# A change to a kernel

A Trainium2 kernel in raw Bass. Each change is traced through the code before it is run; then its result is given, and at the end why.

## The inputs

From the reference program:

~~~python
kernel_name = 'mk_adaln_ffn_d2_seqx_r4_f29fa9'
~~~

The reference program's inputs, by name, type and shape:

~~~text
x: float32 [8, 256, 1024]
condB_thresholds: float32 [8]
condB_deltas: float32 [8]
condB_zeropoints: float32 [8]
itok_B_0_2: int32 [8]
L0_ffn_router_w: float32 [4, 1024]
L0_ffn_A: float32 [4, 16, 1024]
L0_ffn_B: float32 [4, 1024, 16]
L1_cond_W: float32 [1024, 1024]
L1_cond_lora_A: float32 [5, 1024, 32]
L1_cond_lora_B_w: float32 [1024, 32]
L1_ffn_gate: float32 [8, 16]
L1_ffn_kernel: float32 [1024, 1024]
L1_ffn_bias: float32 [1024]
L1_ffn_lora_A: float32 [16, 32, 1024]
L1_ffn_lora_B: float32 [16, 1024, 32]
L1_ffn_lora_A_shared: float32 [32, 1024]
L1_ffn_lora_B_shared: float32 [1024, 32]
~~~

## The kernel

This version passes the check below.

~~~python
import numpy as np
import concourse.bass as bass
from concourse import mybir
F32 = mybir.dt.float32
F32R = mybir.dt.float32r
I16 = mybir.dt.int16
I32 = mybir.dt.int32
U8 = mybir.dt.uint8
ALU = mybir.AluOpType
ACT = mybir.ActivationFunctionType
AX = mybir.AxisListType.X
P = 128
BATCH = 8
TOK = 256
TT = TOK // P
D = 1024
KT = D // P
G = 8
E, R0 = 4, 16
ER = E * R0
RT = ER + E
R = 32
NL = 16
RG = P // NL
NG = R // RG
LAB = 5
HALF = D // 2
HALVES = 2
STEPS = HALVES * KT
BG = P // R
LEVELS = 63.0
TOP_K = 2.0
ZSLOTS = 3
LORA0 = 4.0
LORA1 = 0.5
def build(nc, a, out_t, itok):
    arena = [(nc.sbuf_base + 31) // 32 * 32]
    def place(name, shape, dt, at=None, after=0):
        size = int(np.prod(shape[1:])) * mybir.dt.size(dt)
        size = (size + 31) // 32 * 32
        if at is None:
            at = arena[0]
            arena[0] += size
        t = nc.alloc_sbuf_tensor_at(name, shape, dt, offset=at + after)
        return t[:], at
    p_hi, _ = place("p_hi", [P, HALVES, KT, HALF], F32R)
    p_lo, p_lo_at = place("p_lo", [P, HALVES, KT, HALF], F32R)
    p_hi_at = p_lo_at - HALVES * KT * HALF * 4
    half_bytes = KT * HALF * 4
    val, _ = place("val", [P, 3, KT, TOK], F32)
    absx, _ = place("absx", [P, KT, TOK], F32)
    level, _ = place("level", [P, 2, KT, TOK], I16)
    inside, _ = place("inside", [P, 2, KT, TOK], U8)
    xq, _ = place("xq", [P, 2, KT, TOK], F32)
    xbuf, xbuf_at = place("xbuf", [P, 2, KT, TOK], F32)
    x_hi, x_hi_at = place("x_hi", [P, 2, KT, TOK], F32R)
    x_lo, x_lo_at = place("x_lo", [P, 2, KT, TOK], F32R)
    ub, ub_at = place("ub", [P, 2, KT, 2 * R], F32)
    tb, tb_at = place("tb", [P, 2, D], F32)
    uall, _ = place("uall", [P, BATCH, KT, R], F32)
    ra, _ = place("ra", [P, KT, RT], F32)
    bet, bet_at = place("bet", [P, KT, 2 * ER], F32)
    mg, _ = place("mg", [P, TT, 2 * ER], F32)
    zt, zt_at = place("zt", [P, ZSLOTS, TOK], F32)
    ident, _ = place("ident", [P, P], F32R)
    bias, _ = place("bias", [P, KT], F32)
    par, _ = place("par", [P, 3, G], F32)
    thr, _ = place("thr", [P, G], F32)
    inv, _ = place("inv", [P, G], F32)
    shift, _ = place("shift", [P, G], F32)
    unshift, _ = place("unshift", [P, G], F32)
    width, _ = place("width", [P, G], F32)
    before, _ = place("before", [P, TT, E, E], F32)
    lg, _ = place("lg", [P, TT, E], F32)
    beats, _ = place("beats", [P, TT, E, E], F32)
    ties, _ = place("ties", [P, TT, E, E], F32)
    rank, _ = place("rank", [P, TT, E], F32)
    best, _ = place("best", [P, TT], F32)
    gap, _ = place("gap", [P, TT, E], F32)
    expo, _ = place("expo", [P, TT, E], F32)
    gates, _ = place("gates", [P, TT, E], F32)
    total, _ = place("total", [P, TT], F32)
    itok_sb, _ = place("itok_sb", [1, BATCH], I32)
    gate_rep, _ = place("gate_rep", [P, BATCH], F32)
    gsel, _ = place("gsel", [P, RG], F32)
    gmix, _ = place("gmix", [P, RG, BATCH], F32)
    la, _ = place("la", [P, NG, D], F32, p_hi_at)
    lb, _ = place("lb", [P, NG, D], F32, p_lo_at)
    kst, _ = place("kst", [P, KT, HALF], F32, p_hi_at, half_bytes)
    aefft, _ = place("aefft", [P, KT, BATCH * R], F32, p_lo_at, half_bytes)
    alt, _ = place("alt", [P, BATCH // BG, D], F32, p_lo_at, half_bytes + KT * BATCH * R * 4)
    kp_hi, _ = place("kp_hi", [P, KT, HALF], F32R, x_hi_at)
    kp_lo, _ = place("kp_lo", [P, KT, HALF], F32R, x_lo_at)
    w_bytes = KT * P * 4
    w_hi = [place(f"w_hi{i}", [P, KT, P], F32R, xbuf_at, 2 * i * w_bytes)[0] for i in range(2)]
    w_lo = [place(f"w_lo{i}", [P, KT, P], F32R, xbuf_at, (2 * i + 1) * w_bytes)[0] for i in range(2)]
    wst = [place(f"wst{i}", [P, KT, P], F32, at)[0] for i, at in enumerate((ub_at, bet_at))]
    ident_raw, _ = place("ident_raw", [P, P], F32, zt_at)
    tst, _ = place("tst", [P, 2, D], F32, tb_at)
    bw, bw_at = place("bw", [P, KT, P], F32)
    bu, _ = place("bu", [P, 2, 2 * R], F32, bw_at)
    cbd, _ = place("cbd", [P, BATCH // BG, P], F32, zt_at, TOK * 4)
    bdmask, _ = place("bdmask", [P, P], F32, zt_at, P * 4)
    bet_hi, _ = place("bet_hi", [P, KT, 2 * ER], F32R, xbuf_at, KT * TOK * 4)
    bet_lo, _ = place("bet_lo", [P, KT, 2 * ER], F32R, xbuf_at, KT * TOK * 4 + KT * 2 * ER * 4)
    assert arena[0] <= nc.sbuf_usable_end, (arena[0], nc.sbuf_usable_end)
    t_dram = nc.dram_tensor("t_dram", (R, BATCH, D), F32).ap()
    bank = [nc.alloc_psum_tensor(f"bank{i}", [P, HALF], F32)[:] for i in range(8)]
    obank, sbank = bank[0:4], bank[4:6]
    zbank, midbank = bank[6], bank[7]
    misc, cbank = zbank, midbank
    mgbank = midbank[:, HALF // 2:HALF]
    sem = nc.alloc_semaphore
    consts_in, lora_in, lb_in, shared_in, bw_in, itok_in, alt_in, ra_in = (
        sem(n) for n in ("consts_in", "lora_in", "lb_in", "shared_in", "bw_in", "itok_in", "alt_in", "ra_in"))
    xq_in = [sem("xq_in0"), sem("xq_in1")]
    k_in, w_in, bet_in = sem("k_in"), [sem("w_in0"), sem("w_in1")], sem("bet_in")
    par_in = sem("par_in")
    xbuf_in = [sem("xbuf_in0"), sem("xbuf_in1")]
    ub_in = [sem("ub_in0"), sem("ub_in1")]
    tb_in = [sem("tb_in0"), sem("tb_in1")]
    t_stored, v_moved = [sem("t_stored0"), sem("t_stored1")], sem("v_moved")
    out_stored = [sem("out_stored0"), sem("out_stored1")]
    ident_made = sem("ident_made")
    tables, table_step, gmix_made = sem("tables"), sem("table_step"), sem("gmix_made")
    afull, afree, tfull = sem("afull"), sem("afree"), sem("tfull")
    cfull, cbd_made = sem("cfull"), sem("cbd_made")
    vfull, v_made = sem("vfull"), sem("v_made")
    t_made = sem("t_made")
    kfull, k_sum, kp_hi_made, kp_lo_made = sem("kfull"), sem("k_sum"), sem("kp_hi_made"), sem("kp_lo_made")
    w_hi_made, w_lo_made = sem("w_hi_made"), sem("w_lo_made")
    ufull, u_made = sem("ufull"), sem("u_made")
    ofull, p_hi_made, ofree = sem("ofull"), sem("p_hi_made"), sem("ofree")
    abs_made, levels_made, raised = sem("abs_made"), sem("levels_made"), sem("raised")
    valued, masked, merged, q_made = sem("valued"), sem("masked"), sem("merged"), sem("q_made")
    mid_made, gate_step, gap_made, exp_made = sem("mid_made"), sem("gate_step"), sem("gap_made"), sem("exp_made")
    gates_made = sem("gates_made")
    mg_made, mgt_full, mgt_made = sem("mg_made"), sem("mgt_full"), sem("mgt_made")
    x_hi_made, x_lo_made = sem("x_hi_made"), sem("x_lo_made")
    bet_hi_made, bet_lo_made, bpfull, bp_made = sem("bet_hi_made"), sem("bet_lo_made"), sem("bpfull"), sem("bp_made")
    mg_zeroed = sem("mg_zeroed")
    bufull, bu_made = sem("bufull"), sem("bu_made")
    zfull, zt_made = sem("zfull"), sem("zt_made")
    XPARTS = 2
    XK = KT // XPARTS
    RING = len(obank)
    N_CONST = 6
    AHEAD = 10
    TAKEN = [2, 1, 2, 2, 1, 2, 2, 1, 2, 1, 0, 1, 1, 1, 0, 1, 2]
    ORDER = [(c, g) for c in range(BATCH) for g in range(G)]
    SLOTS = STEPS + BATCH * KT
    LAST = STEPS + (BATCH - 1) * KT - 2
    rest, room = len(ORDER) - AHEAD - sum(TAKEN), LAST + 1 - len(TAKEN)
    TAKEN += [(i + 1) * rest // room - i * rest // room for i in range(room)]
    TAKEN += [0] * (SLOTS - len(TAKEN))
    starts = [AHEAD + sum(TAKEN[:i]) for i in range(SLOTS + 1)]
    GROUPS = [ORDER[starts[i]:starts[i + 1]] for i in range(SLOTS)] + [[]]
    DONE = [max([-1] + [i for i in range(SLOTS) if (c, G - 1) in GROUPS[i]]) for c in range(BATCH)]
    MID = {d + 1: c for c, d in enumerate(DONE)}
    GATE = {d + 2: c for c, d in enumerate(DONE)}
    TURN = {d + 3: c for c, d in enumerate(DONE)}
    OUT = {d + 4 if c < ZSLOTS else max(d + 4, STEPS + (c - ZSLOTS + 1) * KT): c for c, d in enumerate(DONE)}
    XAT, ZAT = (3, 5), 5
    CLOSE = [0] * (BATCH - 1) + [3]
    def slot(b, j):
        return STEPS + b * KT + j
    def acc(c):
        return c % 2
    def turn(c, g):
        return acc(c) if g == 0 else 2 if g % 2 else 1 - acc(c)
    x_v = a["xt"].rearrange("(k p) t -> p k t", p=P)
    out_v = out_t.rearrange("(k p) t -> p k t", p=P)
    w_v = a["w"].rearrange("(o p) (i c) -> i p o c", p=P, c=P)
    k_v = a["k"].rearrange("(o p) (h c) -> h p o c", p=P, c=HALF)
    with nc.allow_non_contiguous_dma(reason="rows of 1 KB and small constants"), nc.Block() as block:
        @block.gpsimd
        def _(pool):
            for c in range(BATCH):
                if c >= 2:
                    pool.wait_ge(levels_made, (c - 1) * G)
                    pool.wait_ge(abs_made, c - 1)
                pool.dma_start(xq[:, c % 2], x_v[:, :, c * TOK:(c + 1) * TOK]).then_inc(xq_in[c % 2], 16)
        @block.sync
        def _(sp):
            sp.dma_start(par, a["par"]).then_inc(par_in, 16)
            sp.dma_start(tst[2 * R:3 * R, 0], a["as"]).then_inc(shared_in, 16)
            sp.dma_start(tst[2 * R:3 * R, 1], a["bst"]).then_inc(shared_in, 16)
            for dst, name in ((gate_rep, "gate_rep"), (gsel, "gsel"), (bdmask, "bdmask"), (ident_raw, "ident"),
                              (before, "before"), (bias, "bias")):
                sp.dma_start(dst, a[name]).then_inc(consts_in, 16)
            sp.dma_start(kst, k_v[0]).then_inc(k_in, 16)
            sp.dma_start(la, a["la"]).then_inc(lora_in, 16)
            sp.dma_start(itok_sb, itok).then_inc(itok_in, 16)
            sp.dma_start(bw, a["bw"]).then_inc(bw_in, 16)
            sp.dma_start(wst[0], w_v[0]).then_inc(w_in[0], 16)
            sp.dma_start(ra, a["ra"]).then_inc(ra_in, 16)
            sp.dma_start(lb, a["lb"]).then_inc(lb_in, 16)
            sp.wait_ge(itok_in, 16)
            label = [sp.value_load(itok_sb[0:1, b:b + 1], min_val=0, max_val=LAB - 1) for b in range(BATCH)]
            for b in range(BATCH):
                sp.dma_start(alt[b % BG * R:(b % BG + 1) * R, b // BG],
                             a["alt"][bass.ds(label[b], 1)].rearrange("o r i -> (o r) i")).then_inc(alt_in, 16)
            sp.dma_start(wst[1], w_v[1]).then_inc(w_in[1], 16)
            sp.wait_ge(kp_hi_made, KT)
            sp.wait_ge(kp_lo_made, KT)
            sp.wait_ge(vfull, 1)
            sp.dma_start(kst, k_v[1]).then_inc(k_in, 16)
            for g in range(NG):
                sp.wait_ge(t_made, 2 * (g + 1))
                sp.dma_start(t_dram[g * RG:(g + 1) * RG].rearrange("r b d -> (r b) d"), tst[0:2 * R, g % 2]).then_inc(t_stored[g % 2], 16)
            def adapters(b):
                s = b % 2
                sp.dma_start(ub[:, s, :, 0:R], uall[:, b]).then_inc(ub_in[s], 16)
                sp.dma_start(ub[:, s, :, R:2 * R], a["al"][bass.ds(label[b], 1)].rearrange("o p k r -> p (o k) r")).then_inc(ub_in[s], 16)
            def rows(b):
                sp.dma_start(tb[0:R, b % 2], t_dram[:, b]).then_inc(tb_in[b % 2], 16)
            for n in range(2, STEPS):
                sp.wait_ge(w_hi_made, n - 1)
                sp.wait_ge(w_lo_made, n - 1)
                sp.wait_ge(ufull, min(n - 1, KT))
                sp.dma_start(wst[n % 2], w_v[n % KT]).then_inc(w_in[n % 2], 16)
                if n == KT + 2:
                    for s in range(2):
                        sp.wait_ge(t_stored[s], 16 * NG // 2)
                    sp.wait_ge(kfull, HALVES * KT)
                    sp.wait_ge(v_made, HALVES)
                    for s in range(2):
                        sp.dma_start(tb[R:2 * R, s], tst[3 * R:4 * R, 0]).then_inc(v_moved, 16)
                        rows(s)
            sp.wait_ge(u_made, KT)
            for b in range(2):
                if b == 0:
                    sp.wait_ge(w_hi_made, STEPS - 1)
                    sp.wait_ge(w_lo_made, STEPS - 1)
                adapters(b)
            sp.wait_ge(w_hi_made, STEPS)
            sp.wait_ge(w_lo_made, STEPS)
            sp.dma_start(bet, a["bet"]).then_inc(bet_in, 16)
            sp.wait_ge(ofull, STEPS - 1)
            sp.dma_start(xbuf[:, 0], x_v[:, :, 0:TOK]).then_inc(xbuf_in[0], 16)
            sp.wait_ge(bpfull, HALVES)
            sp.dma_start(xbuf[:, 1], x_v[:, :, TOK:2 * TOK]).then_inc(xbuf_in[1], 16)
            for b in range(BATCH):
                for h in range(HALVES):
                    sp.wait_ge(ofree, STEPS + b * KT + (h + 1) * KT // 2)
                    half = slice(h * KT // 2, (h + 1) * KT // 2)
                    sp.dma_start(out_v[:, half, b * TOK:(b + 1) * TOK], xbuf[:, b % 2, half]).then_inc(out_stored[h], 16)
                    if b + 2 < BATCH:
                        if h == 0:
                            sp.wait_ge(zfull, b + 1)
                            adapters(b + 2)
                        else:
                            rows(b + 2)
                        sp.wait_ge(out_stored[h], 16 * (b + 1))
                        sp.dma_start(xbuf[:, b % 2, half], x_v[:, half, (b + 2) * TOK:(b + 3) * TOK]).then_inc(xbuf_in[b % 2], 16)
            for h in range(HALVES):
                sp.wait_ge(out_stored[h], 16 * BATCH)
        @block.scalar
        def _(act):
            def magnitude(c):
                if c:
                    act.wait_ge(q_made, c)
                nc.scalar.activation(absx, xq[:, c % 2], ACT.Abs).then_inc(abs_made, 1)
            def levels(c, g):
                if g == 0:
                    act.wait_ge(xq_in[c % 2], 16 * (c // 2 + 1))
                if c * G + g >= 2:
                    act.wait_ge(raised, c * G + g - 1)
                nc.scalar.activation(level[:, g % 2], xq[:, c % 2], ACT.Copy, scale=inv[:, g:g + 1]).then_inc(levels_made, 1)
            def raise_levels(c, g):
                act.wait_ge(levels_made, c * G + g + 1)
                if c and g == 2:
                    act.wait_ge(mid_made, c)
                elif g >= 3:
                    act.wait_ge(merged, c * (G - 1) + g - 2)
                elif c and g == 1:
                    act.wait_ge(merged, c * (G - 1))
                elif c and g == 0:
                    act.wait_ge(merged, c * (G - 1) - 1)
                nc.scalar.activation(val[:, turn(c, g)], level[:, g % 2], ACT.Relu, bias=shift[:, g:g + 1],
                                     scale=par[:, 1, g:g + 1]).then_inc(raised, 1)
            def quant(c, g):
                if c == 0 and g == 0:
                    levels(0, 0)
                    magnitude(0)
                if c and g == 1:
                    magnitude(c)
                if g + 1 < G:
                    levels(c, g + 1)
                elif c + 1 < BATCH:
                    levels(c + 1, 0)
                raise_levels(c, g)
            def weight_hi(n):
                act.wait_ge(w_in[n % 2], 16 * (n // 2 + 1))
                if n >= 2:
                    act.wait_ge(ofull, n - 1)
                nc.scalar.activation(w_hi[n % 2], wst[n % 2], ACT.Copy).then_inc(w_hi_made, 1)
            def kp_split(h):
                for o in range(KT):
                    act.wait_ge(k_sum, h * KT + o + 1)
                    if h == 1 and o == 0:
                        act.wait_ge(ofull, KT)
                    nc.scalar.activation(kp_hi[:, o], kst[:, o], ACT.Copy).then_inc(kp_hi_made, 1)
            def v_rows(h):
                act.wait_ge(vfull, h + 1)
                nc.scalar.activation(tst[3 * R:4 * R, 0, h * HALF:(h + 1) * HALF], misc[3 * R:4 * R], ACT.Copy,
                                     scale=LORA1).then_inc(v_made, 1)
            def gate_exp(c):
                act.wait_ge(gap_made, c + 1)
                nc.scalar.activation(expo, gap, ACT.Exp).then_inc(exp_made, 1)
            def gated_out(c):
                act.wait_ge(mgt_full, c + 1)
                if c >= ZSLOTS:
                    act.wait_ge(ofull, STEPS + (c - ZSLOTS + 1) * KT)
                nc.scalar.activation(zt[2 * R:P, c % ZSLOTS], mgbank[ER:2 * ER, 0:TOK], ACT.Copy).then_inc(mgt_made, 1)
            def gated_steps(k):
                if k in OUT:
                    gated_out(OUT[k])
                if k in GATE:
                    gate_exp(GATE[k])
            def x_part(c, p):
                act.wait_ge(xbuf_in[c % 2], 16 + 32 * (c // 2))
                act.wait_ge(ofull, STEPS + max(c - 1, 0) * KT)
                part = slice(p * XK, (p + 1) * XK)
                nc.scalar.activation(x_hi[:, c % 2, part], xbuf[:, c % 2, part], ACT.Copy).then_inc(x_hi_made, 1)
            def bu_out(c):
                act.wait_ge(bufull, c + 1)
                if c >= 2:
                    act.wait_ge(zfull, c - 1)
                nc.scalar.activation(bu[2 * R:P, c % 2], zbank[ER:2 * ER, TOK:TOK + 2 * R], ACT.Copy).then_inc(bu_made, 1)
            def bp_out(s):
                for h in range(HALVES):
                    act.wait_ge(bpfull, h + 1)
                    act.wait_ge(v_moved, 32)
                    nc.scalar.activation(tb[2 * R:P, s, h * HALF:(h + 1) * HALF], sbank[h][ER:2 * ER], ACT.Copy).then_inc(bp_made, 1)
            def rows_out(n):
                g, h = divmod(n, HALVES)
                act.wait_ge(tfull, n + 1)
                if g >= 2 and h == 0:
                    act.wait_ge(t_stored[g % 2], 16 * (g // 2))
                nc.scalar.activation(tst[0:2 * R, g % 2, h * HALF:(h + 1) * HALF], obank[n % RING][0:2 * R],
                                     ACT.Copy).then_inc(t_made, 1)
            act.wait_ge(tables, 1)
            quant(*ORDER[0])
            quant(*ORDER[1])
            kp_split(0)
            weight_hi(0)
            act.wait_ge(consts_in, 16 * N_CONST)
            nc.scalar.activation(ident, ident_raw, ACT.Copy).then_inc(ident_made, 1)
            quant(*ORDER[2])
            for m in range(KT // 2):
                act.wait_ge(afull, m + 1)
                for i in range(2):
                    last = nc.scalar.activation(
                        aefft[:, 2 * m + i].rearrange("p (b g r) -> p b g r", b=BATCH, g=NG),
                        obank[m][:, i * BATCH * R:(i + 1) * BATCH * R].rearrange("p (g r b) -> p b g r", g=NG, b=BATCH), ACT.Copy)
                last.then_inc(afree, 1)
                if m % 2:
                    quant(*ORDER[3 + m // 2])
            quant(*ORDER[5])
            for n in range(NG * HALVES):
                rows_out(n)
                if n % 2:
                    quant(*ORDER[6 + n // 2])
            v_rows(0)
            for c, g in GROUPS[0]:
                quant(c, g)
            def p_out(n):
                act.wait_ge(ofull, n + 1)
                h, i = divmod(n, KT)
                nc.scalar.activation(p_hi[:, h, i], obank[n % RING], ACT.Copy).then_inc(p_hi_made, 1)
            for n in range(STEPS):
                if n == KT:
                    kp_split(1)
                if n + 1 < STEPS:
                    weight_hi(n + 1)
                if n < KT:
                    act.wait_ge(ufull, n + 1)
                    nc.scalar.activation(uall[:, :, n], sbank[n % 2][:, 0:BATCH * R].rearrange("p (b r) -> p b r", b=BATCH),
                                         ACT.Copy).then_inc(u_made, 1)
                if n:
                    p_out(n - 1)
                if n == KT:
                    v_rows(1)
                for c, g in GROUPS[n + 1]:
                    quant(c, g)
                gated_steps(n)
            act.wait_ge(ofull, STEPS)
            act.wait_ge(bet_in, 16)
            nc.scalar.activation(bet_hi, bet, ACT.Copy).then_inc(bet_hi_made, 1)
            p_out(STEPS - 1)
            bu_out(0)
            for p in range(XPARTS):
                x_part(0, p)
            bp_out(0)
            def takes(b, j):
                closed = [[], list(range(CLOSE[b] + 1))] + [[m] for m in range(CLOSE[b] + 1, KT)]
                closed = [[]] * CLOSE[b] + closed
                return closed[j] if j + 1 < KT else closed[KT - 1] + closed[KT]
            for b in range(BATCH):
                for j in range(KT):
                    if j == CLOSE[b]:
                        act.wait_ge(zfull, b + 1)
                        if b >= ZSLOTS:
                            act.wait_ge(ofull, STEPS + (b - ZSLOTS + 1) * KT)
                        nc.scalar.activation(zt[0:2 * R, b % ZSLOTS], zbank[0:2 * R, 0:TOK], ACT.Copy).then_inc(zt_made, 1)
                    if b == 0 and j == 1:
                        bp_out(1)
                    for c, g in GROUPS[slot(b, j) + 1]:
                        quant(c, g)
                    for m in takes(b, j):
                        act.wait_ge(ofull, STEPS + b * KT + m + 1)
                        nc.scalar.activation(xbuf[:, b % 2, m], obank[m % RING][:, 0:TOK], ACT.Identity,
                                             bias=bias[:, m:m + 1]).then_inc(ofree, 1)
                    gated_steps(slot(b, j))
                    if b + 1 < BATCH and j in XAT:
                        x_part(b + 1, XAT.index(j))
                    if b + 1 < BATCH and j == ZAT:
                        bu_out(b + 1)
        @block.vector
        def _(dve):
            def value(c, g):
                dve.wait_ge(raised, c * G + g + 1)
                v = val[:, turn(c, g)]
                nc.vector.tensor_scalar(v, v, width[:, g:g + 1], unshift[:, g:g + 1], ALU.min, ALU.add).then_inc(valued, 1)
            def mask(c, g):
                if g == 1:
                    dve.wait_ge(abs_made, c + 1)
                    if c:
                        dve.wait_ge(merged, c * (G - 1))
                elif g >= 3:
                    dve.wait_ge(merged, c * (G - 1) + g - 2)
                nc.vector.tensor_scalar(inside[:, g % 2], absx, thr[:, g - 1:g], None, ALU.is_le).then_inc(masked, 1)
            def merge(c, g):
                dve.wait_ge(valued, c * G + g + 1)
                dve.wait_ge(masked, c * (G - 1) + g)
                if g >= 2:
                    dve.wait_ge(merged, c * (G - 1) + g - 1)
                nc.vector.copy_predicated(val[:, acc(c)], inside[:, g % 2], val[:, turn(c, g)]).then_inc(merged, 1)
            def finish(c):
                dve.wait_ge(merged, (c + 1) * (G - 1))
                nc.vector.scalar_tensor_tensor(val[:, acc(c)], absx, thr[:, G - 1:G], val[:, acc(c)],
                                               ALU.is_gt, ALU.mult).then_inc(q_made, 1)
            def quant(c, g):
                value(c, g)
                if g == 1:
                    mask(c, 1)
                if g and g + 1 < G:
                    mask(c, g + 1)
                if g:
                    merge(c, g)
                if g + 1 == G:
                    finish(c)
            def weight_lo(n):
                dve.wait_ge(w_hi_made, n + 1)
                if n >= 2:
                    dve.wait_ge(ofull, n - 1)
                nc.vector.tensor_tensor(w_lo[n % 2], wst[n % 2], w_hi[n % 2].bitcast(F32), ALU.subtract).then_inc(w_lo_made, 1)
            def k_add(h, o):
                dve.wait_ge(k_in, 16 * (h + 1))
                dve.wait_ge(kfull, h * KT + o + 1)
                update = zbank if h else sbank[o % 2]
                nc.vector.tensor_tensor(kst[:, o], update, kst[:, o], ALU.add).then_inc(k_sum, 1)
            def kp_lo_part(h):
                for o in range(KT):
                    dve.wait_ge(kp_hi_made, h * KT + o + 1)
                    nc.vector.tensor_tensor(kp_lo[:, o], kst[:, o], kp_hi[:, o].bitcast(F32), ALU.subtract).then_inc(kp_lo_made, 1)
            dve.wait_ge(par_in, 16)
            nc.vector.max(thr, par[:, 0])
            nc.vector.reciprocal(inv, par[:, 1])
            nc.vector.tensor_scalar(width, par[:, 1], LEVELS, None, ALU.mult)
            nc.vector.tensor_tensor(shift, par[:, 1], par[:, 2], ALU.mult).then_inc(table_step, 1)
            dve.wait_ge(table_step, 1)
            nc.vector.tensor_scalar(unshift, shift, -1.0, None, ALU.mult).then_inc(tables, 1)
            dve.wait_ge(consts_in, 16 * N_CONST)
            nc.vector.tensor_tensor(gmix, gate_rep.unsqueeze(1).to_broadcast([P, RG, BATCH]),
                                    gsel.unsqueeze(2).to_broadcast([P, RG, BATCH]), ALU.mult).then_inc(gmix_made, 1)
            nc.vector.memset(mg[:, :, 0:ER], 0.0).then_inc(mg_zeroed, 1)
            GATE_STEPS = 10
            def gate(c):
                done = [0]
                def then(ins):
                    done[0] += 1
                    ins.then_inc(gate_step, 1)
                    dve.wait_ge(gate_step, c * GATE_STEPS + done[0])
                mid = midbank[:, 0:TT * RT].rearrange("p (t m) -> p t m", t=TT)
                dve.wait_ge(mid_made, c + 1)
                then(nc.vector.tensor_copy(lg, mid[:, :, ER:RT]))
                then(nc.vector.reduce_max(best, lg, AX))
                nc.vector.tensor_tensor(gap, lg, best.unsqueeze(2).to_broadcast([P, TT, E]), ALU.subtract).then_inc(gap_made, 1)
                mine = lg.unsqueeze(3).to_broadcast([P, TT, E, E])
                other = lg.unsqueeze(2).to_broadcast([P, TT, E, E])
                then(nc.vector.tensor_tensor(ties, other, mine, ALU.is_equal))
                then(nc.vector.tensor_tensor(ties, ties, before, ALU.mult))
                then(nc.vector.tensor_tensor(beats, other, mine, ALU.is_gt))
                then(nc.vector.tensor_tensor(beats, beats, ties, ALU.add))
                then(nc.vector.reduce_sum(rank, beats, AX))
                dve.wait_ge(exp_made, c + 1)
                then(nc.vector.scalar_tensor_tensor(gates, rank, TOP_K, expo, ALU.is_lt, ALU.mult))
                then(nc.vector.reduce_sum(total, gates, AX))
                then(nc.vector.reciprocal(total, total))
                nc.vector.scalar_tensor_tensor(gates, gates, LORA0, total.unsqueeze(2).to_broadcast([P, TT, E]),
                                               ALU.mult, ALU.mult).then_inc(gates_made, 1)
                dve.wait_ge(gates_made, c + 1)
                nc.vector.tensor_tensor(mg[:, :, ER:2 * ER].rearrange("p t (e r) -> p t e r", e=E), mid[:, :, 0:ER].rearrange("p t (e r) -> p t e r", e=E),
                                        gates.unsqueeze(3).to_broadcast([P, TT, E, R0]), ALU.mult).then_inc(mg_made, 1)
            def x_part(c, p):
                dve.wait_ge(x_hi_made, c * XPARTS + p + 1)
                part = slice(p * XK, (p + 1) * XK)
                nc.vector.tensor_tensor(x_lo[:, c % 2, part], xbuf[:, c % 2, part], x_hi[:, c % 2, part].bitcast(F32),
                                        ALU.subtract).then_inc(x_lo_made, 1)
            quant(*ORDER[0])
            for o in range(KT):
                k_add(0, o)
            kp_lo_part(0)
            weight_lo(0)
            for i in range(1, 6):
                quant(*ORDER[i])
            dve.wait_ge(cfull, 1)
            for q in range(BATCH // BG):
                last = nc.vector.scalar_tensor_tensor(cbd[:, q], cbank[:, q * P:(q + 1) * P], LORA1, bdmask, ALU.mult, ALU.mult)
            last.then_inc(cbd_made, 1)
            for i in range(6, AHEAD):
                quant(*ORDER[i])
            def p_out(n):
                dve.wait_ge(p_hi_made, n + 1)
                h, i = divmod(n, KT)
                nc.vector.tensor_tensor(p_lo[:, h, i], obank[n % RING], p_hi[:, h, i].bitcast(F32), ALU.subtract).then_inc(ofree, 1)
            for n in range(STEPS):
                if 0 < n <= KT:
                    k_add(1, n - 1)
                if n == KT:
                    kp_lo_part(1)
                if n + 1 < STEPS:
                    weight_lo(n + 1)
                if n:
                    p_out(n - 1)
                for c, g in GROUPS[n]:
                    quant(c, g)
                if n in GATE:
                    gate(GATE[n])
            dve.wait_ge(bet_hi_made, 1)
            nc.vector.tensor_tensor(bet_lo, bet, bet_hi.bitcast(F32), ALU.subtract).then_inc(bet_lo_made, 1)
            p_out(STEPS - 1)
            for p in range(XPARTS):
                x_part(0, p)
            for b in range(BATCH):
                for j in range(KT):
                    for c, g in GROUPS[slot(b, j)]:
                        quant(c, g)
                    if slot(b, j) in GATE:
                        gate(GATE[slot(b, j)])
                    if b + 1 < BATCH and j - 1 in XAT:
                        x_part(b + 1, XAT.index(j - 1))
        @block.tensor
        def _(pe):
            mm = nc.tensor.matmul
            gm = gmix.rearrange("p r b -> p (r b)")
            pe.wait_ge(gmix_made, 1)
            def k_update(h, o):
                if h:
                    pe.wait_ge(k_in, 32)
                    pe.wait_ge(v_made, 1)
                    pe.wait_ge(k_sum, KT + o)
                elif o >= 2:
                    pe.wait_ge(k_sum, o - 1)
                mm(zbank if h else sbank[o % 2], tst[2 * R:3 * R, 0, o * P:(o + 1) * P], tst[2 * R:3 * R, 1, h * HALF:(h + 1) * HALF],
                   start=True, stop=True).then_inc(kfull, 1)
            def v_product(h):
                pe.wait_ge(k_sum, (h + 1) * KT)
                if h == 0:
                    pe.wait_ge(bw_in, 16)
                else:
                    pe.wait_ge(v_made, 1)
                for o in range(KT):
                    last = mm(misc, bw[:, o], kst[:, o], start=o == 0, stop=o == KT - 1)
                last.then_inc(vfull, 1)
            pe.wait_ge(shared_in, 32)
            pe.wait_ge(k_in, 16)
            for o in range(KT):
                k_update(0, o)
            pe.wait_ge(lora_in, 16)
            for o in range(KT):
                at = o % 2 * BATCH * R
                for g in range(NG):
                    last = mm(obank[o // 2][:, at + g * BATCH * RG:at + (g + 1) * BATCH * RG], la[:, g, o * P:(o + 1) * P], gm,
                              start=True, stop=True)
                if o % 2:
                    last.then_inc(afull, 1)
            v_product(0)
            pe.wait_ge(bw_in, 16)
            pe.wait_ge(afree, KT // 2)
            for o in range(KT):
                last = mm(cbank[:, 0:BATCH * R], bw[:, o], aefft[:, o], start=o == 0, stop=o == KT - 1)
            last.then_inc(cfull, 1)
            pe.wait_ge(lb_in, 16)
            for n in range(NG * HALVES):
                g, h = divmod(n, HALVES)
                if n >= RING:
                    pe.wait_ge(t_made, n - RING + 1)
                mm(obank[n % RING][0:2 * R], gm, lb[:, g, h * HALF:(h + 1) * HALF], start=True, stop=True).then_inc(tfull, 1)
            def mid(c):
                pe.wait_ge(q_made, c + 1)
                pe.wait_ge(ra_in, 16)
                if c:
                    pe.wait_ge(mgt_made, c)
                for t in range(TT):
                    for k in range(KT):
                        last = mm(midbank[:, t * RT:(t + 1) * RT], val[:, acc(c), k, t * P:(t + 1) * P], ra[:, k],
                                  start=k == 0, stop=k == KT - 1)
                last.then_inc(mid_made, 1)
            def gated_turn(c):
                pe.wait_ge(mg_made, c + 1)
                if c == 0:
                    pe.wait_ge(mg_zeroed, 1)
                for t in range(TT):
                    last = mm(mgbank[:, t * P:(t + 1) * P], mg[:, t], ident.bitcast(F32), start=True, stop=True)
                last.then_inc(mgt_full, 1)
            def z_begin(c):
                t = c % 2
                pe.wait_ge(ub_in[t], 32 * (c // 2 + 1))
                pe.wait_ge(bet_in, 16)
                if c:
                    pe.wait_ge(zt_made, c)
                    pe.wait_ge(bu_made, c)
                for k in range(KT):
                    last = mm(zbank[:, TOK:TOK + 2 * R], bet[:, k], ub[:, t, k], start=k == 0, stop=k == KT - 1)
                last.then_inc(bufull, 1)
                pe.wait_ge(xbuf_in[t], 16 + 32 * (c // 2))
                for k in range(KT):
                    mm(zbank[0:2 * R, 0:TOK], ub[:, t, k], xbuf[:, t, k], start=k == 0, stop=False)
            def z_end(c):
                pe.wait_ge(bu_made, c + 1)
                pe.wait_ge(mgt_made, c + 1)
                mm(zbank[0:2 * R, 0:TOK], bu[2 * R:P, c % 2], zt[2 * R:P, c % ZSLOTS], start=False, stop=True).then_inc(zfull, 1)
            pe.wait_ge(ident_made, 1)
            pe.wait_ge(alt_in, 16 * BATCH)
            pe.wait_ge(cbd_made, 1)
            for n in range(STEPS):
                h, i = divmod(n, KT)
                if h == 0:
                    pe.wait_ge(w_in[n % 2], 16 * (n // 2 + 1))
                    if i < 2:
                        pe.wait_ge(k_sum, KT - 1 + i)
                    else:
                        pe.wait_ge(u_made, i - 1)
                    for o in range(KT):
                        mm(sbank[i % 2][:, 0:BATCH * R], wst[n % 2][:, o], aefft[:, o], start=o == 0, stop=False)
                    for q in range(BATCH // BG):
                        last = mm(sbank[i % 2][:, q * P:(q + 1) * P], alt[:, q, i * P:(i + 1) * P], cbd[:, q],
                                  start=False, stop=q == BATCH // BG - 1)
                    last.then_inc(ufull, 1)
                pe.wait_ge(w_lo_made, n + 1)
                if n < RING:
                    pe.wait_ge(t_made, NG * HALVES - RING + 1 + n)
                else:
                    pe.wait_ge(ofree, n - RING + 1)
                for o in range(KT):
                    if i == 0:
                        pe.wait_ge(kp_lo_made, h * KT + o + 1)
                    mm(obank[n % RING], w_hi[n % 2][:, o], kp_hi[:, o], start=o == 0, stop=False)
                    mm(obank[n % RING], w_hi[n % 2][:, o], kp_lo[:, o], start=False, stop=False)
                    if o == 0 and i * P // HALF == h:
                        mm(obank[n % RING][:, i * P % HALF:i * P % HALF + P], ident, ident, start=False, stop=False)
                    last = mm(obank[n % RING], w_lo[n % 2][:, o], kp_hi[:, o], start=False, stop=o == KT - 1)
                last.then_inc(ofull, 1)
                if h == 0:
                    k_update(1, i)
                if n == KT - 1:
                    v_product(1)
                if n in MID:
                    mid(MID[n])
                if n in TURN:
                    gated_turn(TURN[n])
            z_begin(0)
            pe.wait_ge(bet_lo_made, 1)
            pe.wait_ge(k_sum, HALVES * KT)
            for h in range(HALVES):
                for k in range(KT):
                    pe.wait_ge(ofree, h * KT + k + 1)
                    mm(sbank[h], bet_hi[:, k], p_hi[:, h, k], start=k == 0, stop=False)
                    mm(sbank[h], bet_hi[:, k], p_lo[:, h, k], start=False, stop=False)
                    last = mm(sbank[h], bet_lo[:, k], p_hi[:, h, k], start=False, stop=k == KT - 1)
                last.then_inc(bpfull, 1)
            z_end(0)
            for b in range(BATCH):
                s = b % 2
                pe.wait_ge(x_lo_made, (b + 1) * XPARTS)
                for j in range(KT):
                    h, at = j // (KT // 2), j % (KT // 2) * P
                    pe.wait_ge(ofree, STEPS + b * KT + j - RING + 1)
                    o = obank[j % RING][:, 0:TOK]
                    for k in range(KT):
                        mm(o, p_hi[:, h, k, at:at + P], x_hi[:, s, k], start=k == 0, stop=False)
                        mm(o, p_hi[:, h, k, at:at + P], x_lo[:, s, k], start=False, stop=False)
                        mm(o, p_lo[:, h, k, at:at + P], x_hi[:, s, k], start=False, stop=False)
                    if j == CLOSE[b]:
                        if b:
                            z_end(b)
                        pe.wait_ge(zt_made, b + 1)
                        pe.wait_ge(tb_in[s], 16 * (b // 2 + 1))
                        pe.wait_ge(v_moved, 32)
                        pe.wait_ge(bp_made, HALVES * min(b + 1, 2))
                    for m in range(CLOSE[b] + 1) if j == CLOSE[b] else [j] if j > CLOSE[b] else []:
                        mm(obank[m % RING][:, 0:TOK], tb[:, s, m * P:(m + 1) * P], zt[:, b % ZSLOTS], start=False, stop=True).then_inc(ofull, 1)
                    if slot(b, j) in MID:
                        mid(MID[slot(b, j)])
                    if slot(b, j) in TURN:
                        gated_turn(TURN[slot(b, j)])
                    if b + 1 < BATCH and j == ZAT:
                        z_begin(b + 1)
def kernel(**inputs):
    import concourse.bacc as bacc
    from concourse.bass_utils import run_bass_kernel_spmd
    v = {k: np.asarray(x) for k, x in inputs.items()}
    c = np.ascontiguousarray
    i4, i16 = np.arange(E), np.arange(P)
    before = np.broadcast_to((i4[None, :] < i4[:, None]).astype(np.float32), (P, TT, E, E))
    arrays = {
        "xt": c(v["x"].reshape(BATCH * TOK, D).T),
        "par": c(np.broadcast_to(np.stack([v["condB_thresholds"], v["condB_deltas"], v["condB_zeropoints"]]), (P, 3, G))),
        "ra": c(np.concatenate([v["L0_ffn_A"].reshape(ER, D), v["L0_ffn_router_w"]]).reshape(RT, KT, P).transpose(2, 1, 0)),
        "bet": c(np.tile(v["L0_ffn_B"].reshape(E, KT, P, R0).transpose(2, 1, 0, 3).reshape(P, KT, ER), (1, 1, 2))),
        "w": c(v["L1_cond_W"]),
        "k": c(v["L1_ffn_kernel"]),
        "as": c(v["L1_ffn_lora_A_shared"]),
        "bst": c(v["L1_ffn_lora_B_shared"].T),
        "la": c(v["L1_ffn_lora_A"].transpose(1, 0, 2).reshape(NG, P, D).transpose(1, 0, 2)),
        "lb": c(v["L1_ffn_lora_B"].transpose(2, 0, 1).reshape(NG, P, D).transpose(1, 0, 2)),
        "gate_rep": c(np.tile(v["L1_ffn_gate"].T, (RG, 1))),
        "bw": c(np.tile(v["L1_cond_lora_B_w"].reshape(KT, P, R).transpose(1, 0, 2), (1, 1, BG))),
        "al": c(v["L1_cond_lora_A"].reshape(LAB, KT, P, R).transpose(0, 2, 1, 3)),
        "alt": c(v["L1_cond_lora_A"].transpose(0, 2, 1)),
        "bias": c(v["L1_ffn_bias"].reshape(KT, P).T),
        "gsel": (i16[:, None] // NL == np.arange(RG)[None, :]).astype(np.float32),
        "bdmask": (i16[:, None] // R == i16[None, :] // R).astype(np.float32),
        "ident": np.eye(P, dtype=np.float32),
        "before": c(before),
        "itok": c(v["itok_B_0_2"].reshape(1, BATCH)),
    }
    nc = bacc.Bacc("TRN2", target_bir_lowering=False, num_devices=1)
    aps = {k: nc.dram_tensor(f"{k}_in", x.shape, mybir.dt.from_np(x.dtype), kind="ExternalInput").ap() for k, x in arrays.items()}
    out_t = nc.dram_tensor("out_t", (D, BATCH * TOK), F32, kind="ExternalOutput").ap()
    itok = aps.pop("itok")
    build(nc, aps, out_t, itok)
    r = run_bass_kernel_spmd(nc, [{f"{k}_in": x for k, x in arrays.items()}], core_ids=[0])
    return c(r.results[0]["out_t"].T).reshape(BATCH, TOK, D)
~~~

## The check

Each version is built for the chip and then run in the instruction-level simulator with its race detector on. The run must end, and the outputs must be finite and agree with the reference within bounds. A version can fail by a data race, a semaphore race, a deadlock, NaN or inf, wrong values, a read of memory that it has not written, or a refusal by the build. The simulator fills memory that was never written with NaN and refuses most reads of bytes that still belong to an earlier tile.

## Change 1, to the kernel above

~~~diff
--- before.py
+++ after.py
@@ -106,7 +106,7 @@
     assert arena[0] <= nc.sbuf_usable_end, (arena[0], nc.sbuf_usable_end)
     t_dram = nc.dram_tensor("t_dram", (R, BATCH, D), F32).ap()
     bank = [nc.alloc_psum_tensor(f"bank{i}", [P, HALF], F32)[:] for i in range(8)]
-    obank, sbank = bank[0:4], bank[4:6]
+    obank, sbank, cols = bank[0:4], bank[4:6], bank[0:6]
     zbank, midbank = bank[6], bank[7]
     misc, cbank = zbank, midbank
     mgbank = midbank[:, HALF // 2:HALF]
@@ -144,12 +144,13 @@
     XPARTS = 2
     XK = KT // XPARTS
     RING = len(obank)
+    CRING = len(cols)
     N_CONST = 6
     AHEAD = 10
     TAKEN = [2, 1, 2, 2, 1, 2, 2, 1, 2, 1, 0, 1, 1, 1, 0, 1, 2]
     ORDER = [(c, g) for c in range(BATCH) for g in range(G)]
     SLOTS = STEPS + BATCH * KT
-    LAST = STEPS + (BATCH - 1) * KT - 2
+    LAST = STEPS + BATCH * KT - 8
     rest, room = len(ORDER) - AHEAD - sum(TAKEN), LAST + 1 - len(TAKEN)
     TAKEN += [(i + 1) * rest // room - i * rest // room for i in range(room)]
     TAKEN += [0] * (SLOTS - len(TAKEN))
@@ -157,11 +158,15 @@
     GROUPS = [ORDER[starts[i]:starts[i + 1]] for i in range(SLOTS)] + [[]]
     DONE = [max([-1] + [i for i in range(SLOTS) if (c, G - 1) in GROUPS[i]]) for c in range(BATCH)]
     MID = {d + 1: c for c, d in enumerate(DONE)}
-    GATE = {d + 2: c for c, d in enumerate(DONE)}
-    TURN = {d + 3: c for c, d in enumerate(DONE)}
-    OUT = {d + 4 if c < ZSLOTS else max(d + 4, STEPS + (c - ZSLOTS + 1) * KT): c for c, d in enumerate(DONE)}
+    RANK = {d + 2: c for c, d in enumerate(DONE)}
+    GATE = {d + 3: c for c, d in enumerate(DONE)}
+    TURN = {d + 4: c for c, d in enumerate(DONE)}
+    OUT = {d + 5 if c < ZSLOTS else max(d + 5, STEPS + (c - ZSLOTS + 1) * KT): c for c, d in enumerate(DONE)}
     XAT, ZAT = (3, 5), 5
-    CLOSE = [0] * (BATCH - 1) + [3]
+    CLOSE = [0] * (BATCH - 1) + [5]
+    ZOUT = [b * KT + (CLOSE[b] + 1 if CLOSE[b] else 0) for b in range(BATCH)]
+    LAG = 2
+    TAKE = [max(q + LAG, ZOUT[q // KT]) for q in range(BATCH * KT)]
     def slot(b, j):
         return STEPS + b * KT + j
     def acc(c):
@@ -313,11 +318,6 @@
                 if c >= ZSLOTS:
                     act.wait_ge(ofull, STEPS + (c - ZSLOTS + 1) * KT)
                 nc.scalar.activation(zt[2 * R:P, c % ZSLOTS], mgbank[ER:2 * ER, 0:TOK], ACT.Copy).then_inc(mgt_made, 1)
-            def gated_steps(k):
-                if k in OUT:
-                    gated_out(OUT[k])
-                if k in GATE:
-                    gate_exp(GATE[k])
             def x_part(c, p):
                 act.wait_ge(xbuf_in[c % 2], 16 + 32 * (c // 2))
                 act.wait_ge(ofull, STEPS + max(c - 1, 0) * KT)
@@ -382,9 +382,12 @@
                     p_out(n - 1)
                 if n == KT:
                     v_rows(1)
+                if n in OUT:
+                    gated_out(OUT[n])
                 for c, g in GROUPS[n + 1]:
                     quant(c, g)
-                gated_steps(n)
+                if n in RANK:
+                    gate_exp(RANK[n])
             act.wait_ge(ofull, STEPS)
             act.wait_ge(bet_in, 16)
             nc.scalar.activation(bet_hi, bet, ACT.Copy).then_inc(bet_hi_made, 1)
@@ -393,30 +396,32 @@
             for p in range(XPARTS):
                 x_part(0, p)
             bp_out(0)
-            def takes(b, j):
-                closed = [[], list(range(CLOSE[b] + 1))] + [[m] for m in range(CLOSE[b] + 1, KT)]
-                closed = [[]] * CLOSE[b] + closed
-                return closed[j] if j + 1 < KT else closed[KT - 1] + closed[KT]
-            for b in range(BATCH):
-                for j in range(KT):
-                    if j == CLOSE[b]:
-                        act.wait_ge(zfull, b + 1)
-                        if b >= ZSLOTS:
-                            act.wait_ge(ofull, STEPS + (b - ZSLOTS + 1) * KT)
-                        nc.scalar.activation(zt[0:2 * R, b % ZSLOTS], zbank[0:2 * R, 0:TOK], ACT.Copy).then_inc(zt_made, 1)
-                    if b == 0 and j == 1:
-                        bp_out(1)
+            for q in range(BATCH * KT + LAG):
+                b, j = divmod(q, KT)
+                if q in ZOUT:
+                    z = ZOUT.index(q)
+                    act.wait_ge(zfull, z + 1)
+                    if z >= ZSLOTS:
+                        act.wait_ge(ofull, STEPS + (z - ZSLOTS + 1) * KT)
+                    nc.scalar.activation(zt[0:2 * R, z % ZSLOTS], zbank[0:2 * R, 0:TOK], ACT.Copy).then_inc(zt_made, 1)
+                if q == 1:
+                    bp_out(1)
+                if slot(b, j) in OUT:
+                    gated_out(OUT[slot(b, j)])
+                if b < BATCH:
                     for c, g in GROUPS[slot(b, j) + 1]:
                         quant(c, g)
-                    for m in takes(b, j):
-                        act.wait_ge(ofull, STEPS + b * KT + m + 1)
-                        nc.scalar.activation(xbuf[:, b % 2, m], obank[m % RING][:, 0:TOK], ACT.Identity,
-                                             bias=bias[:, m:m + 1]).then_inc(ofree, 1)
-                    gated_steps(slot(b, j))
-                    if b + 1 < BATCH and j in XAT:
-                        x_part(b + 1, XAT.index(j))
-                    if b + 1 < BATCH and j == ZAT:
-                        bu_out(b + 1)
+                for m in range(BATCH * KT):
+                    if TAKE[m] == q:
+                        act.wait_ge(ofull, STEPS + m + 1)
+                        nc.scalar.activation(xbuf[:, m // KT % 2, m % KT], cols[m % CRING][:, 0:TOK], ACT.Identity,
+                                             bias=bias[:, m % KT:m % KT + 1]).then_inc(ofree, 1)
+                if slot(b, j) in RANK:
+                    gate_exp(RANK[slot(b, j)])
+                if b + 1 < BATCH and j in XAT:
+                    x_part(b + 1, XAT.index(j))
+                if b + 1 < BATCH and j == ZAT:
+                    bu_out(b + 1)
         @block.vector
         def _(dve):
             def value(c, g):
@@ -477,28 +482,30 @@
                                     gsel.unsqueeze(2).to_broadcast([P, RG, BATCH]), ALU.mult).then_inc(gmix_made, 1)
             nc.vector.memset(mg[:, :, 0:ER], 0.0).then_inc(mg_zeroed, 1)
             GATE_STEPS = 10
-            def gate(c):
-                done = [0]
-                def then(ins):
-                    done[0] += 1
-                    ins.then_inc(gate_step, 1)
-                    dve.wait_ge(gate_step, c * GATE_STEPS + done[0])
+            def then(ins, n):
+                ins.then_inc(gate_step, 1)
+                dve.wait_ge(gate_step, n)
+            def order(c):
+                n = c * GATE_STEPS
                 mid = midbank[:, 0:TT * RT].rearrange("p (t m) -> p t m", t=TT)
                 dve.wait_ge(mid_made, c + 1)
-                then(nc.vector.tensor_copy(lg, mid[:, :, ER:RT]))
-                then(nc.vector.reduce_max(best, lg, AX))
+                then(nc.vector.tensor_copy(lg, mid[:, :, ER:RT]), n + 1)
+                then(nc.vector.reduce_max(best, lg, AX), n + 2)
                 nc.vector.tensor_tensor(gap, lg, best.unsqueeze(2).to_broadcast([P, TT, E]), ALU.subtract).then_inc(gap_made, 1)
                 mine = lg.unsqueeze(3).to_broadcast([P, TT, E, E])
                 other = lg.unsqueeze(2).to_broadcast([P, TT, E, E])
-                then(nc.vector.tensor_tensor(ties, other, mine, ALU.is_equal))
-                then(nc.vector.tensor_tensor(ties, ties, before, ALU.mult))
-                then(nc.vector.tensor_tensor(beats, other, mine, ALU.is_gt))
-                then(nc.vector.tensor_tensor(beats, beats, ties, ALU.add))
-                then(nc.vector.reduce_sum(rank, beats, AX))
+                then(nc.vector.tensor_tensor(ties, other, mine, ALU.is_equal), n + 3)
+                then(nc.vector.tensor_tensor(ties, ties, before, ALU.mult), n + 4)
+                then(nc.vector.tensor_tensor(beats, other, mine, ALU.is_gt), n + 5)
+                then(nc.vector.tensor_tensor(beats, beats, ties, ALU.add), n + 6)
+                then(nc.vector.reduce_sum(rank, beats, AX), n + 7)
+            def gate(c):
+                n = c * GATE_STEPS
+                mid = midbank[:, 0:TT * RT].rearrange("p (t m) -> p t m", t=TT)
                 dve.wait_ge(exp_made, c + 1)
-                then(nc.vector.scalar_tensor_tensor(gates, rank, TOP_K, expo, ALU.is_lt, ALU.mult))
-                then(nc.vector.reduce_sum(total, gates, AX))
-                then(nc.vector.reciprocal(total, total))
+                then(nc.vector.scalar_tensor_tensor(gates, rank, TOP_K, expo, ALU.is_lt, ALU.mult), n + 8)
+                then(nc.vector.reduce_sum(total, gates, AX), n + 9)
+                then(nc.vector.reciprocal(total, total), n + 10)
                 nc.vector.scalar_tensor_tensor(gates, gates, LORA0, total.unsqueeze(2).to_broadcast([P, TT, E]),
                                                ALU.mult, ALU.mult).then_inc(gates_made, 1)
                 dve.wait_ge(gates_made, c + 1)
@@ -522,6 +529,11 @@
             last.then_inc(cbd_made, 1)
             for i in range(6, AHEAD):
                 quant(*ORDER[i])
+            def ranks(k):
+                if k in RANK:
+                    order(RANK[k])
+                if k in GATE:
+                    gate(GATE[k])
             def p_out(n):
                 dve.wait_ge(p_hi_made, n + 1)
                 h, i = divmod(n, KT)
@@ -537,8 +549,7 @@
                     p_out(n - 1)
                 for c, g in GROUPS[n]:
                     quant(c, g)
-                if n in GATE:
-                    gate(GATE[n])
+                ranks(n)
             dve.wait_ge(bet_hi_made, 1)
             nc.vector.tensor_tensor(bet_lo, bet, bet_hi.bitcast(F32), ALU.subtract).then_inc(bet_lo_made, 1)
             p_out(STEPS - 1)
@@ -548,8 +559,7 @@
                 for j in range(KT):
                     for c, g in GROUPS[slot(b, j)]:
                         quant(c, g)
-                    if slot(b, j) in GATE:
-                        gate(GATE[slot(b, j)])
+                    ranks(slot(b, j))
                     if b + 1 < BATCH and j - 1 in XAT:
                         x_part(b + 1, XAT.index(j - 1))
         @block.tensor
@@ -688,27 +698,35 @@
                 pe.wait_ge(x_lo_made, (b + 1) * XPARTS)
                 for j in range(KT):
                     h, at = j // (KT // 2), j % (KT // 2) * P
-                    pe.wait_ge(ofree, STEPS + b * KT + j - RING + 1)
-                    o = obank[j % RING][:, 0:TOK]
+                    q = b * KT + j
+                    if q < RING:
+                        pe.wait_ge(ofree, STEPS)
+                    elif q < CRING:
+                        pe.wait_ge(bp_made, 2 * HALVES)
+                    else:
+                        pe.wait_ge(ofree, STEPS + q - CRING + 1)
+                    o = cols[q % CRING][:, 0:TOK]
                     for k in range(KT):
                         mm(o, p_hi[:, h, k, at:at + P], x_hi[:, s, k], start=k == 0, stop=False)
                         mm(o, p_hi[:, h, k, at:at + P], x_lo[:, s, k], start=False, stop=False)
                         mm(o, p_lo[:, h, k, at:at + P], x_hi[:, s, k], start=False, stop=False)
                     if j == CLOSE[b]:
-                        if b:
+                        if j:
                             z_end(b)
                         pe.wait_ge(zt_made, b + 1)
                         pe.wait_ge(tb_in[s], 16 * (b // 2 + 1))
                         pe.wait_ge(v_moved, 32)
                         pe.wait_ge(bp_made, HALVES * min(b + 1, 2))
                     for m in range(CLOSE[b] + 1) if j == CLOSE[b] else [j] if j > CLOSE[b] else []:
-                        mm(obank[m % RING][:, 0:TOK], tb[:, s, m * P:(m + 1) * P], zt[:, b % ZSLOTS], start=False, stop=True).then_inc(ofull, 1)
+                        mm(cols[(b * KT + m) % CRING][:, 0:TOK], tb[:, s, m * P:(m + 1) * P], zt[:, b % ZSLOTS], start=False, stop=True).then_inc(ofull, 1)
                     if slot(b, j) in MID:
                         mid(MID[slot(b, j)])
                     if slot(b, j) in TURN:
                         gated_turn(TURN[slot(b, j)])
                     if b + 1 < BATCH and j == ZAT:
                         z_begin(b + 1)
+                if b + 1 < BATCH and CLOSE[b + 1] == 0:
+                    z_end(b + 1)
 def kernel(**inputs):
     import concourse.bacc as bacc
     from concourse.bass_utils import run_bass_kernel_spmd
~~~

### Trace

1. The hunks, in order.
- `cols = bank[0:6]`: output columns now ring over banks 0-5, which include `sbank`; `CRING` = 6.
- `LAST` goes from 70 to 72, which moves the quantization groups.
- `RANK` is new at d+2; `GATE`, `TURN` and `OUT` move one slot later.
- `CLOSE[7]` becomes 5; `ZOUT`, `LAG` and `TAKE` are new.
- ACT: `gated_steps` is removed; `gated_out` now precedes the quants and `gate_exp` follows at `RANK`. The batch loop becomes a flat loop over q.
- DVE: `gate` is split into `order` and `gate`, with explicit `gate_step` counts.
- PE: new bank waits; `z_end(b+1)` moves to the end of batch b.

2. Schedule numbers. The 17 fixed `TAKEN` entries sum to 22, so rest = 64-10-22 = 32 and room = 73-17 = 56. The cumulative count after slot 17+i is 32+4(i+1)//7.
`DONE` = -1, 3, 8, 16, 30, 44, 58, 72.
`MID` = 0, 4, 9, 17, 31, 45, 59, 73.
`RANK` = 1, 5, 10, 18, 32, 46, 60, 74.
`GATE` = 2, 6, 11, 19, 33, 47, 61, 75.
`TURN` = 3, 7, 12, 20, 34, 48, 62, 76.
`OUT` = 4, 8, 13, 24, 35, 49, 63, 77.
No key is lost within any of the dicts, and all lie below 80.

3. Does `mid(1)` deadlock with `gated_out(0)`, both now in slot 4? `mid(1)` does `pe.wait_ge(mgt_made, c)` with 1. ACT at n=4 first waits `ofull` 4 and `ufull` 5. PE posts the latter early in its own slot 4, before `mid`. Then `gated_out(0)` waits `mgt_full` 1, from PE slot 3. Only after it does ACT run `GROUPS[5]` = ORDER[18:20], whose (2,2) does `act.wait_ge(mid_made, c)` with 2. With `gated_out` after the quants that would be a cycle; the printed order puts it first. Closed.

4. Other `mid_made` waits. (3,2) is index 26, in slot 11, issued by ACT at n=10; it needs `mid(2)` at slot 9, which needs `OUT` 8. (4,2) is index 34, in slot 22, and needs `mid(3)` at 17 and `OUT` 13. (5,2) is index 42, in slot 36, and needs `mid(4)` at 31 and `OUT` 24. Later ones have `OUT` 35, 49, 63 ahead of `MID` 45, 59, 73. All of these precede.

5. Gate split. `order(0)` runs on DVE at slot 1 after `mid_made` 1, from PE slot 0. ACT's `gate_exp(0)` ends n=1 and waits `gap_made` 1. DVE reaches `order` with w_hi and p_hi that ACT issued earlier in n=1, so there is no cycle. `gate(0)` at slot 2 waits `exp_made` 1.
Counts: `order` has 7 `then` calls (n+1..n+7) and `gate` 3 (n+8..n+10), which is `GATE_STEPS` = 10. `gate(c)` at d+3 always precedes the next `order`, since consecutive `DONE` values differ by at least 4. The step count therefore has one value at each wait.
`rank` is complete at n+7. `expo` cannot be overwritten early, because the next exp needs the next `gap_made`, queued behind the previous `gate`. `gap` is safe because `gate` waits for exp. The Trainium skill's VectorE page warns that same-engine read-after-write needs a semaphore; the `then` waits and `gates_made` supply it.

6. midbank between `order` and `gate`. `gate` still reads `mid[:, :, 0:ER]` one slot later. Could PE overwrite it? `gated_turn(c)` waits `mg_made`, and `mid(c+1)` waits `mgt_made` c+1. PE does not write bank 7 in between, and ACT reads it only after `mgt_full`. Closed.

7. Banks 4 and 5, the new sharing. Columns q=0..3 wait `ofree` 16, so all DVE reads of obank in `p_out` are over. Columns 4 and 5 write what ACT reads in `bp_out(1)`: `pe.wait_ge(bp_made, 2 * HALVES)` is 4, the total of both `bp_out` calls. ACT runs `bp_out(1)` at q=1, needing `bpfull` 2 and, at q=0, `zfull` 1; PE posted both before column 0. There is no cycle and no bank collision.

8. Ring for q>=6. The wait `ofree` >= 16+q-5 means takes 0..q-6 are done, and the last of these emptied the same bank. q=6 needs take 0; `TAKE[0]` = 2, and ACT then waits `ofull` 17. A middle trip: q=47 needs take 41, at ACT q=43. ACT's first take waits for PE, which already passed `ofree` 16, so DVE and ACT increments do not mix. ACT is strict FIFO, so counts follow m.

9. Last batch. Columns 56..61 use banks 2, 3, 4, 5, 0, 1, all open together and each in its own bank, so no `start` clears another's bits. Column 61 needs `ofree` 72, i.e. take 55, with `TAKE[55]` = 57. `z_end(7)` needs `mgt_made` 8: TURN is at q=60, and ACT's `gated_out(7)` at q=61 waits `mgt_full` 8 and `ofull` 56. ACT has no takes from q=58 to q=61. At q=62 (`ZOUT[7]`) ACT waits `zfull` 8, copies zt, then takes 56..60, for which PE's six closing matmuls still need from ACT only `zt_made` 8. Column 62 needs take 56, also at q=62. Takes 61, 62, 63 come at q=63, 64, 65; the loop ends at 65. Index use at b=8 is guarded by `if b < BATCH` and `b + 1 < BATCH`. Closed.

10. Early `z_end(b+1)`. It needs `bu_made` b+2, from ACT at (b,5), and `mgt_made` b+2. Tightest is c=6: TURN is slot 62, ACT's `gated_out(6)` is at slot 63 waiting `ofull` 48, and PE needs it at the end of slot 63. ACT takes no later PE event before it. ACT at `ZOUT` = 8b then waits `zfull` b+1, already on its way. `z_begin(b+2)` waits `zt_made` b+2 before reusing zbank. `z_end(0)` remains printed before the loop and `z_end(7)` fires once through `if j:`, so each batch has exactly one.

11. zt slot reuse. `zt` writes for z>=3 wait `ofull` 16+8(z-2), all columns of batch z-3; at slot 24 that is 24, reached when PE ends q=7. PE's q=7 needs only take 1, at ACT q=3. Closed.

12. xbuf, given the lag of 2. Batch b-1's last take is now at (b,1). `x_part(b+1, 0)` at (b,3) waits `xbuf_in`, reloaded by SP after `ofree` 16+8b and `out_stored`. Nothing in that SP chain needs PE past batch b's column 0. `rows(b+2)` overwrites `tb` only after all eight takes, and `adapters` only after `zfull`. Batch b takes overwrite xbuf after PE's `z_begin(b)` and `x_lo_made`, both ahead of the `ofull` they wait on.

13. DVE against ACT in the batches. RANK 60 is (5,4): DVE runs `order` before `x_part(6,0)`, whose x_hi ACT issued at j=3. RANK 46 is (3,6), in the same form. `mid` for each sits one PE slot earlier. No cycle.

14. Forecast. No fault stands. The riskiest new access is columns 4 and 5 written into the former `sbank` while ACT may still read it; `pe.wait_ge(bp_made, 2 * HALVES)` closes it. The closest schedule is slot 4, closed by `gated_out` preceding the quants. The arithmetic is unchanged, so the version should pass.

Verdict before the run: it passes the check (chance of passing: 90 in 100).

### Result

The version passed the check.

## Why change 1 passed

A near version deadlocked:

~~~text
DeadlockException: Deadlock detected!
simulate(): machine quiescent with 42 timeline(s) still parked — deadlock:
  core 0 I-121: parked on SemWait { wait: SyncWait { sync_type: semaphore, id: 150, ant_name: Some("levels_made"), wait_mode: sem_ge_imm, wait_value: Some(24), wait_reg: None }, receive_overhead_ns: 8 }
  core 0 I-1460: parked on SemWait { wait: SyncWait { sync_type: semaphore, id: 142, ant_name: Some("w_hi_made"), wait_mode: sem_ge_imm, wait_value: Some(7), wait_reg: None }, receive_overhead_ns: 11 }
[cut]
~~~

From that version to this one:

~~~diff
--- before.py
+++ after.py
@@ -319,9 +319,4 @@
                     act.wait_ge(ofull, STEPS + (c - ZSLOTS + 1) * KT)
                 nc.scalar.activation(zt[2 * R:P, c % ZSLOTS], mgbank[ER:2 * ER, 0:TOK], ACT.Copy).then_inc(mgt_made, 1)
-            def gated_steps(k):
-                if k in OUT:
-                    gated_out(OUT[k])
-                if k in RANK:
-                    gate_exp(RANK[k])
             def x_part(c, p):
                 act.wait_ge(xbuf_in[c % 2], 16 + 32 * (c // 2))
@@ -388,7 +383,10 @@
                 if n == KT:
                     v_rows(1)
+                if n in OUT:
+                    gated_out(OUT[n])
                 for c, g in GROUPS[n + 1]:
                     quant(c, g)
-                gated_steps(n)
+                if n in RANK:
+                    gate_exp(RANK[n])
             act.wait_ge(ofull, STEPS)
             act.wait_ge(bet_in, 16)
@@ -409,4 +407,6 @@
                 if q == 1:
                     bp_out(1)
+                if slot(b, j) in OUT:
+                    gated_out(OUT[slot(b, j)])
                 if b < BATCH:
                     for c, g in GROUPS[slot(b, j) + 1]:
@@ -417,5 +417,6 @@
                         nc.scalar.activation(xbuf[:, m // KT % 2, m % KT], cols[m % CRING][:, 0:TOK], ACT.Identity,
                                              bias=bias[:, m % KT:m % KT + 1]).then_inc(ofree, 1)
-                gated_steps(slot(b, j))
+                if slot(b, j) in RANK:
+                    gate_exp(RANK[slot(b, j)])
                 if b + 1 < BATCH and j in XAT:
                     x_part(b + 1, XAT.index(j))
~~~

The riskiest place is ACT's trip n=4. With `OUT` at d+5, `gated_out(0)` falls in slot 4, the same slot as `mid(1)`. PE's `mid(1)` runs `pe.wait_ge(mgt_made, c)` with value 1, which only `gated_out(0)` posts. In that trip ACT also issues `GROUPS[5]`, whose (2,2) runs `act.wait_ge(mid_made, c)` with value 2. The code therefore needs `gated_out(OUT[n])` before the quants, and the passing version puts it there.

The near version called `gated_steps(n)` after the quants. ACT then waited for `mid(1)` while `mid(1)` waited for ACT. The message fits. With ACT stuck at n=4, `weight_hi(5)` is the last one issued, so `w_hi_made` stops at 6. The wait for 7 is likely DVE's `weight_lo(6)`. Levels stop at (2,3), a count of 20, so the wait for 24 is likely the Pool queue's reload of `xq` for c=4. The printed part does not name the core pair, since the list is cut.

The kernel before the change kept the old order safely because `OUT` was d+4: `gated_out(0)` sat in slot 3, one trip before (2,2). The rule comes from the code: each engine issues its waits in program order, so the post must precede the wait that depends on it.

On a chip. No chip run of this version is shown, and a pass in the simulator leaves that open.

The trace in hindsight. The forecast was right. Step 3 decided it: it named slot 4, `mgt_made` 1, `mid_made` 2 and (2,2) in `GROUPS[5]`, and said that `gated_out` after the quants would be a cycle, which is what the near version's run shows. The recount gives the same `DONE`, `MID`, `RANK`, `GATE`, `TURN` and `OUT`, the same ring waits (17 for q=6, 58 for q=47, 72 for q=61) and the same last takes at q=63, 64 and 65. The pass also settles, for the simulator, the doubts on banks 4 and 5 and on the early `z_end`. No step rested on left-out lines.

To carry over. When a stage is moved one slot later in a hand-made schedule across engines, check for each slot that the engine issues its post before any wait in the same slot that depends, through another engine, on that post.
